# A change to a kernel

A Trainium2 kernel in raw Bass. Each change is traced through the code before it is run; then its result is given, and at the end why.

## The inputs

The reference program's inputs, by name, type and shape:

~~~text
x: float32 [32, 128, 256]
ctx_1024: float32 [32, 128, 256]
g_xattn: float32 [1]
g_ffn: float32 [1]
L0_xattn_wq_w: float32 [256, 256]
L0_xattn_wq_b: float32 [256]
L0_xattn_wk_w: float32 [256, 256]
L0_xattn_wk_b: float32 [256]
L0_xattn_wv_w: float32 [256, 256]
L0_xattn_wv_b: float32 [256]
L0_xattn_dense_w: float32 [256, 256]
L0_xattn_dense_b: float32 [256]
L0_ffn_router_w: float32 [256, 14]
L0_ffn_w1: float32 [14, 256, 512]
L0_ffn_b1: float32 [14, 512]
L0_ffn_w2: float32 [14, 512, 256]
L0_ffn_b2: float32 [14, 256]
~~~

## The kernel

This version passes the check below. Parts that the changes do not touch are left out, as marked.

~~~python
from contextlib import ExitStack
import numpy as np
import concourse.bass as bass
from concourse import mybir
P = 128
B = 32
D = 256
DC = D // P
H = 16
DH = D // H
HQ = 4
QUADS = H // HQ
RT = 32
HT = RT // DH
VB = 32
HG = H // DC
E = 14
F = 512
FC = F // P
TOK = B * P
REGION = TOK + P
HALF = P // 2
MIXED = E
FULL = (TOK // HALF - 1 - MIXED + 1) // 2
SLOTS = FULL + MIXED
R = 5
# ... lines 27 to 43 left out
HEAD_OF = [ch * HG + HT * q + v for q in range(QUADS) for ch in range(DC) for v in range(HT)]
# ... lines 45 to 55 left out
FIRST_CONSTS = P + HT
def build_constants():
# ... lines 58 to 60 left out
    blocks = {
        "ident": (p == j),
        "headmask": (p // DH) % HT == np.arange(HT)[None, :],
# ... lines 64 to 70 left out
        "token": P * np.arange(B)[None, :] + p,
# ... lines 72 to 77 left out
class Batch:
# ... lines 79 to 85 left out
    def ok(self, last=B - 1):
# ... lines 87 to 93 left out
def run_steps(eng, step):
    for t in range(12):
        step(Batch(0, t))
    with eng.Fori(3, B // 4 - 1) as i:
        for j in range(4):
            step(Batch(i, j))
    for t in range(B - 4, B + 2):
        step(Batch(t // 4, t % 4))
def transfers(s, mixed):
    return sum(1 if u < FULL else mixed for u in range(s % R, s + 1, R))
def batch(n):
    return Batch(0, n)
def flamingo_kernel(nc, x, ctxt, gates, wq, wk, wv, wd, wd_turned, bqk, bv, bd, bd_column, rw, w1b, b1, w2, consts, out):
    token_rows = nc.dram_tensor("token_rows", [TOK + P, ROW], F32, kind="Internal").ap()
    token_names = nc.dram_tensor("token_names", [NAMES, 2], I32, kind="Internal").ap()
    x_view = x.rearrange("b s d -> s b d")
    out_rows = out.rearrange("b s d -> (b s) d")
    with ExitStack() as ctx:
        def sb(name, shape, dt=F32):
            return ctx.enter_context(nc.sbuf_tensor(name, shape, dt))
        def sem(name):
            return ctx.enter_context(nc.semaphore(name))
        w_ring = sb("w_ring", [P, R, UPW])
        W2 = sb("W2", [P, E, FC, D])
        C = sb("C", [P, consts.shape[1]])
        def const(name):
            a, b = CONST_COLS[name]
            return C[:, a:b]
        ident = const("ident")
        later_bf = sb("later_bf", [P, HQ, RT], BF16)
        rows_of_bf = sb("rows_of_bf", [P, P // RT, P], BF16)
        before_bf = sb("before_bf", [P, P], BF16)
        ones_bf = sb("ones_bf", [P, P], BF16)
        rows = sb("rows", [P, 4, ROW])
        gate_raw = sb("gate_raw", [P, 2])
        gate = sb("gate", [P, 2])
        half = sb("half", [P, 1])
        logits = sb("logits", [P, 4, E])
        onehot = sb("onehot", [P, 2, E], BF16)
        pair_seen = sb("pair_seen", [P, E], BF16)
        seen = sb("seen", [P, E], BF16)
        route_max = sb("route_max", [P, 2])
        route_eq = sb("route_eq", [P, 2, E])
        route_order = sb("route_order", [P, 2, E])
        route_pick = sb("route_pick", [P, 2])
        shifted = sb("shifted", [P, 2, E])
        exp_logits = sb("exp_logits", [P, 2, E])
        exp_sum = sb("exp_sum", [P, 2])
        exp_inv = sb("exp_inv", [P, 2])
        rank_at = sb("rank_at", [P, 2, E])
        pos_f = sb("pos_f", [P, 2])
        pos = sb("pos", [P, 4], I32)
        name = sb("name", [P, 4, 2], I32)
        stats = sb("stats", [P, 4, 6])
        moments = sb("moments", [P, 4, 2])
        rstd = sb("rstd", [P, 4, 3])
        given = sb("given", [P, 4, E])
        summed = sb("summed", [P, 4, E])
        scaled = sb("scaled", [P, E])
        from_mean = sb("from_mean", [P, 2, E])
        centred = sb("centred", [P, E])
        rw_sum = sb("rw_sum", [P, E])
        rw_bias = sb("rw_bias", [P, E])
        stats2 = sb("stats2", [P, 4, 6])
        guarded2 = sb("guarded2", [P, 4, 1])
        negmax = sb("negmax", [P, 2, H])
        rsum = sb("rsum", [P, 2, H])
        rinv = sb("rinv", [P, H])
        ARENA = 17000
        arena = sb("arena", [P, ARENA])
        taken = [0]
        def part(n):
            taken[0] += n
            assert taken[0] <= ARENA, taken
            return arena[:, taken[0] - n:taken[0]]
# ... lines 169 to 188 stand in the diff
        rinv_rep = part(D)
        rinv_t = part(D)
        attn_t = part(D)
        W1 = arena[:, 0:E * DC * F].rearrange("p (e n) -> p e n", e=E)
        u_sb = arena[:, E * DC * F:E * DC * F + 2 * F].rearrange("p (r n) -> p r n", r=2)
        bd_rep = attn_t
        bv_rep = x_biased[:, 3, :].rearrange("p (c s) -> p c s", c=DC)
        g_rows = sb("g_rows", [P, R, ROW])
        g_xt = sb("g_xt", [P, 3, DC, P])
        hid_t = sb("hid_t", [P, 3, FC, P])
        g_xn = sb("g_xn", [P, 3, D])
        wd_turned_sb = hid_t[:, 0, :, :].rearrange("p f s -> p (f s)").rearrange("p (c n) -> p c n", c=DC)
        bd_spread = hid_t[:, 1, 0:DC, :]
        ones = hid_t[:, 2, 0, :]
        g_out = sb("g_out", [P, R, D])
        g_name = sb("g_name", [P, R, 2], I32)
        fetch_idx = sb("fetch_idx", [P, R], I32)
        slot_names = sb("slot_names", [P, SLOTS, 2], I32)
        slot_table = sb("slot_table", [P, 2, FULL], I32)
        half_table = sb("half_table", [P, 3, MIXED], I32)
        b1_sb = sb("b1_sb", [P, E * FC])
        slot_rows = slot_table[:, 0, :]
        slot_expert = slot_table[:, 1, :]
        half_rows = half_table[:, 0, :]
        half_expert = half_table[:, 1, :]
        fixed_rows = half_table[:, 2, :]
        t_tiles = sb("t_tiles", [P, E])[:, :]
        t_cum = sb("t_cum", [P, E])[:, :]
        t_one = sb("t_one", [P, E])[:, :]
        t_past = sb("t_past", [P, E])[:, :]
        t_key = sb("t_key", [P, E])[:, :]
        t_at = sb("t_at", [P, E + 1])[:, :]
        t_low = sb("t_low", [P, E])[:, :]
        t_left = sb("t_left", [P, E])[:, :]
        t_halves = sb("t_halves", [P, E])[:, :]
        t_fixed = sb("t_fixed", [P, E])[:, :]
        t_high = sb("t_high", [P, E])[:, :]
        t_taken = sb("t_taken", [P, E + 1])[:, :]
        t_round = sb("t_round", [P, E])[:, :]
        t_key_base = sb("t_key_base", [P, E])[:, :]
        t_e = sb("t_e", [P, 1])[:, :]
        t_c = sb("t_c", [P, 1])[:, :]
        t_row = sb("t_row", [P, 1])[:, :]
        bank = [ctx.enter_context(nc.psum_tensor(f"bank{k}", [P, 512], F32)) for k in range(8)]
        hid_bank = [bank[RING[k]] for k in range(R)]
        y_bank = [bank[k] for k in (4, 6, 4, 6, 7)]
        turned_bank = [bank[0], bank[2]]
        gates_loaded = sem("gates_loaded")
        small_loaded = sem("small_loaded")
        bqk_loaded = sem("bqk_loaded")
        ident_loaded = sem("ident_loaded")
        consts_loaded = sem("consts_loaded")
        q_w_loaded = sem("q_w_loaded")
        k_w_loaded = sem("k_w_loaded")
        v_w_loaded = sem("v_w_loaded")
        out_w_loaded = sem("out_w_loaded")
        experts_loaded = sem("experts_loaded")
        x_loaded = [sem(f"x_loaded{r}") for r in range(4)]
        c_loaded = [sem(f"c_loaded{r}") for r in range(4)]
        idle_written = sem("idle_written")
        setup_pool = sem("setup_pool")
        ones_written = sem("ones_written")
        tanh_done = sem("tanh_done")
        consts_cast = sem("consts_cast")
        bv_spread = sem("bv_spread")
        out_bias_done = sem("out_bias_done")
        router_loaded = sem("router_loaded")
        router_folded = sem("router_folded")
        router_wide = sem("router_wide")
        router_bias_done = sem("router_bias_done")
        router_ready = sem("router_ready")
        logits_scaled = sem("logits_scaled")
        given_step = sem("given_step")
# ... lines 262 to 271 left out
        x_used = sem("x_used")
# ... lines 273 to 281 left out
        scores_ready = sem("scores_ready")
# ... lines 283 to 296 left out
        attn_ready = sem("attn_ready")
# ... lines 298 to 343 left out
        def _(sp):
            def hold(sem_, value):
                wait(sp, sem_, value)
                if not isinstance(value, int):
                    sp.sem_inc(load_waits, 1)
            def load_x(b):
                hold(x_used, b.n - 3)
                hold(xn_ready, b.n - 3)
                sp.dma_start(x_in[:, b.slot, :], x_view[:, bass.ds(b.n, 1), :]
                             .rearrange("s b d -> s (b d)")).then_inc(x_loaded[b.slot], 16)
            def load_c(b):
                hold(v_done, b.n - 3)
                sp.dma_start(c_in[:, b.slot, :, :].rearrange("p c s -> p (c s)"),
                             ctxt[:, bass.ds(b.n, 1), :].rearrange("p b n -> p (b n)")
                             ).then_inc(c_loaded[b.slot], 16)
            def store(b):
                hold(rstd2_ready, b.n + 1)
                sp.dma_start(token_rows[bass.ds(b.n * P, P), :], rows[:, b.slot, :]).then_inc(row_stored[b.slot], 16)
            def load_names(r, s):
                row = sp.value_load(slot_rows[0:1, bass.ds(s, 1)], min_val=0, max_val=NAMES - P)
                sp.dma_start(slot_names[:, bass.ds(s, 1), :].rearrange("p s o -> p (s o)"), token_names[bass.ds(row, P), :]
                             ).then_inc(names_loaded[r], 16)
            def load_half_names(r, s):
                j = s - FULL
                for at, where in ((0, half_rows), (HALF, fixed_rows)):
                    row = sp.value_load(where[0:1, j:j + 1], min_val=0, max_val=NAMES - HALF)
                    sp.dma_start(slot_names[at:at + HALF, s, :], token_names[bass.ds(row, HALF), :]
                                 ).then_inc(names_loaded[r], 16)
            def load_resident(e, behind=0):
                hold(base_ready, behind)
                sp.dma_start(W1[:, e, :], w1b[e, :, 0:DC * F]).then_inc(resident_loaded[e], 16)
            def load_up(r, s):
                ex = sp.value_load(slot_expert[0:1, bass.ds(s, 1)], min_val=0, max_val=E - 1)
                sp.dma_start(w_ring[:, r, :], w1b[bass.ds(ex, 1), :, :].rearrange("e p n -> (e p) n")
                             ).then_inc(up_loaded[r], 16)
            def step(t):
                if t.ok() and not (t.static and t.n < 2):
                    load_x(t)
                    load_c(t)
                b = t.back(7)
                if b.ok():
                    store(b)
                if t.static and 5 <= t.n < 12:
                    for e in (2 * (t.n - 5), 2 * (t.n - 5) + 1):
                        sp.dma_start(W2[:, e, :, :].rearrange("p c n -> p (c n)"), w2[e]).then_inc(experts_loaded, 16)
            load_x(Batch(0, 0))
            sp.dma_start(C[:, 0:FIRST_CONSTS], consts[:, 0:FIRST_CONSTS]).then_inc(ident_loaded, 16)
            sp.dma_start(wq_sb, wq).then_inc(q_w_loaded, 16)
            load_x(Batch(0, 1))
            sp.dma_start(C[:, FIRST_CONSTS:], consts[:, FIRST_CONSTS:]).then_inc(consts_loaded, 16)
            sp.dma_start(wv_sb, wv).then_inc(v_w_loaded, 16)
            load_c(Batch(0, 1))
            sp.dma_start(wd_sb[:, :, 0:D], wd).then_inc(out_w_loaded, 16)
            sp.dma_start(rw_sb, rw).then_inc(out_w_loaded, 16)
            sp.dma_start(wd_turned_sb, wd_turned).then_inc(router_loaded, 16)
            run_steps(sp, step)
            def next_up(s):
                hold(hid_t_ready, s - R + 1)
                hold(base_ready, s - R + 1)
                load_up(s % R, s)
            for r in range(4):
                hold(name_stored[r], 16 * (EARLY_BATCHES // 4) + 16)
            hold(tables_ready, 1)
            load_names(0, 0)
            load_names(1, 1)
            load_up(0, 0)
            store(batch(27))
            load_names(2, 2)
            load_up(1, 1)
            load_names(3, 3)
            load_names(4, 4)
            load_up(2, 2)
            load_up(3, 3)
            store(batch(28))
            load_up(4, 4)
# ... lines 419 to 433 stand in the diff
                hold(name_stored[r], 16 * (B // 4) + 16)
            hold(tables_ready, 2)
# ... lines 436 to 451 stand in the diff
        def _(pool):
            pool.memset(half[:, :], -0.5)
            pool.memset(ones_bf[:, :], 1.0).then_inc(ones_written, 1)
            pool.memset(values, 0.0)
            pool.memset(seen[:, :], 0.0)
            pool.memset(ones, 1.0)
            idle_row = g_out[:, 0:2, :].rearrange("p r d -> p (r d)")[:, 0:ROW]
            no_names = g_rows.rearrange("p r d -> p (r d)").bitcast(I32)[:, 0:NAMES // P * 2]
            def blank_out():
                pool.memset(idle_row, 0.0).then_inc(setup_pool, 1)
                pool.memset(no_names, NO_TOKEN).then_inc(setup_pool, 1)
            def write_blanks():
                pool.wait_ge(setup_pool, 2)
                pool.dma_start(token_rows[TOK:TOK + P, :], idle_row).then_inc(idle_written, 16)
                blank = token_names.rearrange("(p n) o -> p (n o)", p=P)
                for r in range(4):
                    n = slice(r * NAMES // P // 2, (r + 1) * NAMES // P // 2)
                    pool.dma_start(blank[:, n], no_names[:, n]).then_inc(name_stored[r], 16)
            def hold(sem_, value):
                wait(pool, sem_, value)
                if not isinstance(value, int):
                    pool.sem_inc(pool_waits, 1)
            def guarded(var, safe, counter):
                pool.tensor_scalar(safe, var, EPS, None, ALU.add).then_inc(counter, 1)
            def inverse_std(b, safe, at, counter, done_):
                hold(counter, b.n + 1)
                pool.tensor_tensor(at, safe, half[:, :], ALU.pow).then_inc(done_, 1)
            def guarded_rows(h):
                hold(moments2_ready, h.n + 1)
                guarded(rows[:, h.slot, RSTD:ROW], guarded2[:, h.slot, :], rstd2_step)
            def inverse_rows(h):
                inverse_std(h, guarded2[:, h.slot, :], rows[:, h.slot, RSTD:ROW], rstd2_step, rstd2_ready)
            def scatter_name(b):
                pool.indirect_dma_start(
                    out=token_names, out_offset=bass.IndirectOffsetOnAxis(ap=pos[:, b.slot:b.slot + 1], axis=0),
                    in_=name[:, b.slot, :], in_offset=None).then_inc(name_stored[b.slot], 16)
            def mask_keys(n):
                hold(k_ready, n.n + 1)
                hold(scores_ready, n.n - 1)
                for ch in range(DC):
                    ins = pool.tensor_tensor(
                        k_masked[:, n.par, ch, :, :],
                        k_t[:, ch, :].rearrange("p (o s) -> p o s", o=1).to_broadcast([P, HT, P]),
                        const("headmask").rearrange("p (v o) -> p v o", o=1).to_broadcast([P, HT, P]),
                        ALU.mult)
                ins.then_inc(k_masked_ready, 1)
            def fetch(r, s, source=token_rows):
                hold(names_loaded[r], 16 * transfers(s, 2))
                pool.tensor_copy(fetch_idx[:, r:r + 1], slot_names[:, bass.ds(s, 1), 0]).then_inc(fetch_named, 1)
                hold(fetch_named, s + 1)
                pool.indirect_dma_start(
                    out=g_rows[:, r, :], out_offset=None, in_=source,
                    in_offset=bass.IndirectOffsetOnAxis(ap=fetch_idx[:, r:r + 1], axis=0)
                ).then_inc(rows_fetched[r], 16)
            def store(r, s):
                hold(idx_ready, s + 1)
                hold(out_ready, s + 1)
                pool.indirect_dma_start(
                    out=out_rows, out_offset=bass.IndirectOffsetOnAxis(ap=g_name[:, r, 0:1], axis=0),
                    in_=g_out[:, r, :], in_offset=None, bounds_check=TOK - 1, oob_is_err=False
                ).then_inc(out_stored[r], 16)
            early_rows = token_rows[0:EARLY_BATCHES * P, :]
            def fetch_behind(s):
                hold(base_ready, s + 1)
                fetch(s % R, s + R)
            def replicate(c):
                hold(rinv_ready, c.n + 1)
                for gr in range(DC):
                    ins = pool.tensor_copy(
                        rinv_rep[:, gr * P:(gr + 1) * P].rearrange("p (j e w) -> p j e w", j=HQ, e=HT),
                        rinv[:, gr * HG:(gr + 1) * HG].rearrange("p (e j o) -> p j e o", j=HQ, o=1)
                        .to_broadcast([P, HQ, HT, DH]))
                ins.then_inc(rinv_rep_ready, 1)
# ... lines 525 to 556 left out
            def step(t):
# ... lines 558 to 589 left out
                if a2.ok():
                    hold(x_loaded[a2.slot], (a2.round + 1) * 16)
                    hold(x2_ready, a2.n - 3)
                    pool.tensor_tensor(x_biased[:, a2.slot, :], x_in[:, a2.slot, :], resid_bias,
                                       ALU.add).then_inc(x_used, 1)
# ... lines 595 to 642 left out
            for r in range(4):
                hold(row_stored[r], 16 * (B // 4))
# ... lines 645 to 651 left out
        def _(act):
            act.dma_start(gate_raw[:, :], gates.to_broadcast([P, 2])).then_inc(gates_loaded, 16)
            act.dma_start(c_in[:, 0, :, :].rearrange("p c s -> p (c s)"), ctxt[:, 0, :]).then_inc(c_loaded[0], 16)
# ... lines 655 to 661 left out
            def hold(sem_, value):
                wait(act, sem_, value)
                if not isinstance(value, int):
                    act.sem_inc(scalar_waits, 1)
            def load_up(r, s):
                ex = act.value_load(slot_expert[0:1, bass.ds(s, 1)], min_val=0, max_val=E - 1)
                act.dma_start(w_ring[:, r, :], w1b[bass.ds(ex, 1), :, :].rearrange("e p n -> (e p) n")
                              ).then_inc(up_loaded[r], 16)
            def load_half(r, s):
                j = s - FULL
                ex = act.value_load(half_expert[0:1, j:j + 1], min_val=0, max_val=E - 1)
                weights = w1b[bass.ds(ex, 1), :, :].rearrange("e p n -> (e p) n")
# ... lines 674 to 683 left out
            def expert_in(s):
# ... lines 685 to 687 left out
                if s + R < FULL:
                    load_up(s % R, s + R)
                else:
                    if s + R == FULL:
# ... lines 692 to 694 left out
            def half_gelu(s):
                r, j = s % R, s - FULL
# ... lines 697 to 738 left out
            def spread_values(b):
                act.wait_ge(v_done, b.n + 1)
                wait(act, av_done, b.n - 3)
                for e_ in range(HT):
# ... lines 743 to 766 left out
            last = batch(B - 1)
# ... lines 768 to 779 left out
            for s in range(R, FULL):
                expert_in(s)
            for s in range(FULL, SLOTS):
                half_in(s)
        @block.vector
        def _(dve):
# ... lines 786 to 790 left out
                dve.tensor_copy(before_bf[:, :], const("before")).then_inc(consts_cast, 1)
# ... lines 792 to 867 left out
            def take_full():
                dve.wait_ge(slot_lines, 1)
                dve.tensor_scalar(t_high, t_cum, float(FULL - EARLY), None, ALU.min)
                dve.scalar_tensor_tensor(t_fixed, t_taken[:, 0:E], float(P), const("region"), ALU.mult, ALU.add)
                link(dve.tensor_tensor(t_low, t_cum, t_tiles, ALU.subtract))
                link(dve.tensor_scalar(t_low, t_low, float(FULL - EARLY), None, ALU.min))
# ... lines 874 to 912 left out
            def hidden(s):
                j = s - FULL
# ... lines 915 to 917 left out
            def full_slot(s):
# ... lines 919 to 921 left out
                if s == FULL - 2:
                    hidden(FULL)
# ... lines 924 to 935 left out
            def maxima(b, q):
                dve.wait_ge(scores_ready, b.n + 1)
# ... lines 938 to 945 left out
            def normed(n):
                dve.wait_ge(rstd_ready, n.n + 1)
                dve.tensor_scalar(xn[:, n.par, :], x_in[:, n.slot, :], moments[:, n.slot, 0:1], rstd[:, n.slot, 1:2],
# ... lines 949 to 956 left out
            def residual(c, at=bank[0]):
# ... lines 958 to 961 left out
                dve.wait_ge(x_used, c.n + 1)
# ... lines 963 to 987 left out
            def close_route(f, mixed):
# ... lines 989 to 1000 left out
                if not (f.static and f.n == B - 1):
# ... lines 1002 to 1039 left out
            def step(t):
# ... lines 1041 to 1077 left out
                if a2.ok():
# ... lines 1079 to 1081 left out
                    wait(dve, scores_ready, a2.n - 1)
# ... lines 1083 to 1109 left out
                if a.ok():
                    dve.wait_ge(x_loaded[a.slot], (a.round + 1) * 16)
                    dve.bn_stats(stats[:, a.slot, :], x_in[:, a.slot, :]).then_inc(stats_done, 1)
# ... lines 1113 to 1123 left out
            last = batch(B - 1)
# ... lines 1125 to 1156 left out
            norm(3, 3)
            close_route(batch(29), 32)
            finish_logits(last)
            up(3, 3)
            start_out(1, 1)
            choose(last)
            norm(4, 4)
            result(1, 1)
            up(4, 4)
            start_out(2, 2)
            take_early()
            start_out(3, 3)
            dve.wait_ge(mixed_done, 33)
            rank_copy(last).then_inc(mixed_ready, 1)
            close_route(last, 33)
            norm(0, 5)
            remaining_tiles()
            up(0, 5)
            place(t_key_base, P)
            result(2, 2)
            norm(1, 6)
            start_out(4, 4)
            table_lines(EARLY, FULL - EARLY)
            result(3, 3)
            up(1, 6)
            start_out(0, 5)
            for s in range(4, EARLY - 1):
                result(s % R, s)
                start_out((s + 2) % R, s + 2)
                norm((s + 3) % R, s + 3)
                up((s + 3) % R, s + 3)
            norm(2, 12)
            result(4, 9)
            for s in range(EARLY, FULL - 1):
                full_slot(s)
                if s == EARLY + 1:
                    take_full()
                if s == EARLY + 2:
                    half_tiles()
                if s == EARLY + 3:
                    place(t_key_base, HALF)
                if s == EARLY + 4:
                    half_lines()
            for s in range(FULL - 1, SLOTS):
                mixed_slot(s)
        @block.tensor
        def _(pe):
            def counts(at, pair):
                ins = pe.matmul(at, ones_bf[:, :], seen[:, :], start=True, stop=not pair)
                if pair:
                    for r in range(2):
                        ins = pe.matmul(at, ones_bf[:, :], onehot[:, r, :], start=False, stop=(r == 1))
                return ins
            def lines(n, which):
                pe.wait_ge(slot_columns, which)
                pe.matmul(bank[5][0:1, LINES:LINES + n], t_row, ident[:, 0:n], start=True, stop=True)
                return pe.matmul(bank[5][0:1, LINES + n:LINES + 2 * n], t_e, ident[:, 0:n], start=True, stop=True)
            def up_in(r, s, at=bank[3]):
                pe.wait_ge(gx_normed, s + 1)
                if not (isinstance(s, int) and s == 0):
                    pe.wait_ge(gx_ready, s)
                for ch in range(DC):
                    ins = pe.transpose(at[:, ch * P:(ch + 1) * P], g_xn[:, RING[r], ch * P:(ch + 1) * P], ident)
                ins.then_inc(gx_transposed, 1)
            def expert(s):
                return pe.value_load(slot_expert[0:1, bass.ds(s, 1)], min_val=0, max_val=E - 1)
            def up(r, s):
                pe.wait_ge(up_loaded[r], 16 * transfers(s, 3))
                pe.wait_ge(gx_ready, s + 1)
                for f in range(FC):
                    for ch in range(DC):
                        at = ch * F + f * P
# ... lines 1229 to 1236 stand in the diff
                    ins = pe.matmul(y_bank[r][:, 0:D], hid_t[:, RING[r], ch, :],
                                    W2[:, bass.ds(ex, 1), ch, :].rearrange("p e n -> p (e n)"),
                                    start=(ch == 0), stop=(ch == FC - 1))
                ins.then_inc(y_done, 1)
            def half_up(s):
                j = s - FULL
                pe.wait_ge(gx_ready, s + 1)
                wait(pe, hidden_ready, j)
                pe.wait_ge(up_loaded[s % R], 16 * transfers(s, 3))
                pe.wait_ge(resident_loaded[j], 16)
                for ch in range(DC):
                    cols = slice(ch * F, (ch + 1) * F)
                    pe.matmul(bank[5][0:HALF, :], g_xt[:, RING[s % R], ch, 0:HALF], w_ring[:, s % R, cols],
                              start=(ch == 0), stop=(ch == DC - 1))
                    ins = pe.matmul(bank[5][HALF:P, :], g_xt[:, RING[s % R], ch, HALF:P], W1[:, j, cols],
                                    start=(ch == 0), stop=(ch == DC - 1))
                ins.then_inc(half_hid_done, 1)
            def turn(s):
                pe.wait_ge(hidden_ready, s - FULL + 1)
# ... lines 1256 to 1265 stand in the diff
                              start=(ch == 0), stop=(ch == FC - 1))
                    ins = pe.matmul(y_bank[s % R][HALF:P, 0:D], hid_t[:, RING[s % R], ch, HALF:P], W2[:, s - FULL, ch, :],
# ... lines 1268 to 1280 stand in the diff
                    turn(s + 1)
# ... lines 1282 to 1290 stand in the diff
                        rt = slice(RT * q, RT * q + RT)
                        pe.matmul(bank[q][:, :].rearrange("p (v k) -> p v k", v=HQ)[:, :, g * RT:(g + 1) * RT],
                                  rows_of_bf[rt, g, :], later_bf[rt, :, :], start=(g == 0), stop=False)
                for ch in range(DC):
                    for q in range(QUADS):
                        rt = slice(RT * q, RT * q + RT)
                        ins = pe.matmul(bank[q][:, ch * HT * P:(ch + 1) * HT * P], q_t[rt, b.par, ch, :],
                                        k_masked[rt, b.par, ch, :, :].rearrange("p v k -> p (v k)"),
                                        start=False, stop=(ch == DC - 1))
                ins.then_inc(scores_ready, 1)
            def transpose_probs(b, q):
                pe.wait_ge(probs_ready, b.n * 4 + (q + 1))
                for v in range(HQ):
                    ins = pe.transpose(bank[4 + q % 2][:, v * P:(v + 1) * P], probs[:, q, v, :], ident)
                ins.then_inc(probs_transposed, 1)
            def attend(c):
                for q in range(QUADS):
                    g, e_ = q // HT, q % HT
                    for j in range(HQ):
                        ins = pe.matmul(bank[7][VB * j:VB * (j + 1), g * P:(g + 1) * P],
                                        values[:, c.slot, e_, g * HQ + j, :], probs_t[:, q, j, :],
                                        start=(e_ == 0), stop=(e_ == 1))
                ins.then_inc(av_done, 1)
            def fold_router():
                pe.wait_ge(router_loaded, 16)
                pe.wait_ge(v_raw_ready, 1)
                for half_ in range(DC):
                    for ch in range(DC):
                        pe.matmul(bank[7][:, half_ * E:(half_ + 1) * E], wd_turned_sb[:, ch, half_ * P:(half_ + 1) * P],
                                  rw_sb[:, ch, :], start=(ch == 0), stop=(ch == DC - 1))
                for ch in range(DC):
                    ins = pe.matmul(bank[7][:, 32:32 + E], ones, rw_sb[:, ch, :], start=(ch == 0), stop=(ch == DC - 1))
                ins.then_inc(router_folded, 1)
            def router_bias():
                pe.wait_ge(router_wide, 1)
                for ch in range(DC):
                    pe.matmul(bank[7][:, 48:48 + E], bv_rep[:, ch, :], wd_sb[:, ch, D:WIDE], start=(ch == 0), stop=False)
                for ch in range(DC):
                    ins = pe.matmul(bank[7][:, 48:48 + E], bd_spread[:, ch, :], rw_sb[:, ch, :],
                                    start=False, stop=(ch == DC - 1))
                ins.then_inc(router_bias_done, 1)
            def ranks():
                at = bank[5][:, RANK:RANK + 2 * E]
                pe.matmul(at, before_bf[:, :], onehot[:, :, :].rearrange("p r e -> p (r e)"),
                          start=True, stop=False)
                pe.matmul(at[:, E:2 * E], ones_bf[:, :], onehot[:, 0, :], start=False, stop=False)
                for r in range(2):
                    ins = pe.matmul(at[:, r * E:(r + 1) * E], ones_bf[:, :], seen[:, :],
                                    start=False, stop=(r == 1))
                return ins
            def transpose_reciprocals():
                for ch in range(DC):
                    ins = pe.transpose(bank[5][:, ch * P:(ch + 1) * P], rinv_rep[:, ch * P:(ch + 1) * P], ident)
                return ins
            def dense(c, at=bank[0]):
                for ch in range(DC):
                    pe.matmul(at[:, XLOGIT:XLOGIT + E], xh_t[:, c.back(2).slot, ch, :], rw_sb[:, ch, :],
                              start=(ch == 0), stop=(ch == DC - 1))
                pe.wait_ge(attn_ready, c.n + 1)
                for ch in range(DC):
                    ins = pe.matmul(at[:, 0:WIDE], attn_t[:, ch * P:(ch + 1) * P], wd_sb[:, ch, :],
                                    start=(ch == 0), stop=(ch == DC - 1))
                ins.then_inc(dense_done, 1)
            def step(t):
                a1, a, b, c, f = (t.back(k) for k in (1, 2, 3, 4, 6))
                def projected(at, w, src):
                    for half_ in range(DC):
                        for ch in range(DC):
                            ins = pe.matmul(bank[6][:, at + half_ * P:at + (half_ + 1) * P],
                                            w[:, ch, half_ * P:(half_ + 1) * P], src[:, ch, :],
                                            start=(ch == 0), stop=(ch == DC - 1))
                    return ins
                if b.static and b.n == 0:
# ... lines 1364 to 1410 left out
                    if b.static and b.n == 0:
                        pe.wait_ge(bv_spread, 2)
                    wait(pe, mixed_ready, t.n - 3)
                    transpose_probs(b, 1)
                if a.ok():
                    if a.static and a.n == 0:
                        pe.wait_ge(v_w_loaded, 16)
                    if a.static and a.n == 1:
                        pe.wait_ge(router_ready, 1)
                    for ch in range(DC):
                        ins = pe.matmul(bank[7][:, D:2 * D], c_in[:, a.slot, ch, :], wv_sb[:, ch, :],
                                        start=(ch == 0), stop=(ch == DC - 1))
                    ins.then_inc(v_done, 1)
                if b.ok():
                    pe.wait_ge(probs_t_vector, b.n * 2 + 1)
                    transpose_probs(b, 2)
                if a1.ok():
                    if a1.static and a1.n == 0:
                        pe.wait_ge(k_w_loaded, 16)
                    if a.ok():
                        pe.wait_ge(q_ready, a.n + 1)
                    pe.wait_ge(c_loaded[a1.slot], (a1.round + 1) * 16)
                    projected(D, wk_sb, c_in[:, a1.slot, :, :]).then_inc(k_done, 1)
                    if a1.static and a1.n == 0:
                        pe.wait_ge(ident_loaded, 16)
                    pe.wait_ge(xn_ready, a1.n + 1)
                    for ch in range(DC):
                        ins = pe.transpose(bank[6][:, ch * P:(ch + 1) * P], xn[:, a1.par, ch * P:(ch + 1) * P], ident)
                    ins.then_inc(xh_transposed, 1)
                if b.ok():
                    pe.wait_ge(probs_t_vector, b.n * 2 + 2)
                    transpose_probs(b, 3)
            def keep_warm(n):
                wide = ones_bf[:, :].rearrange("p (o k) -> p o k", o=1).to_broadcast([P, HQ, P])
                for _ in range(n):
                    pe.matmul(bank[7][:, :].rearrange("p (v k) -> p v k", v=HQ), ones_bf[:, :], wide,
                              start=True, stop=True)
            pe.wait_ge(ones_written, 1)
            keep_warm(13)
            run_steps(pe, step)
            last = batch(B - 1)
            pe.wait_ge(q_ready, B)
            pe.wait_ge(k_masked_ready, B)
            pe.wait_ge(x2_ready, 30)
            pe.wait_ge(logits_summed, 30)
            scores(last)
            pe.wait_ge(probs_t_scalar, 62)
            pe.wait_ge(rinv_rep_ready, 31)
            transpose_reciprocals().then_inc(mixed_done, 1)
            pe.wait_ge(probs_t_vector, 62)
            pe.wait_ge(v_raw_ready, B)
            attend(batch(30))
            up_in(0, 0, bank[6])
            transpose_probs(last, 0)
            pe.wait_ge(attn_ready, 31)
            dense(batch(30), bank[7])
            pe.wait_ge(mixed_ready, 31)
            transpose_probs(last, 1)
            up(0, 0)
            pe.wait_ge(probs_t_vector, 63)
            transpose_probs(last, 2)
            up_in(1, 1, bank[6])
            pe.wait_ge(probs_t_vector, 64)
            transpose_probs(last, 3)
            up(1, 1)
            up_in(2, 2)
            pe.wait_ge(probs_t_scalar, 64)
            pe.wait_ge(onehot_ready, 30)
            pe.wait_ge(seen_ready, 28)
            ranks()
            pe.wait_ge(rinv_rep_ready, B)
            transpose_reciprocals().then_inc(mixed_done, 1)
            pe.wait_ge(x2_ready, 31)
# ... lines 1484 to 1495 stand in the diff
            pe.wait_ge(onehot_ready, B)
# ... lines 1497 to 1514 stand in the diff
                    lines(MIXED, 3).then_inc(slot_lines, 1)
            for s in range(FULL - 1, SLOTS):
                mixed_slot(s)
def kernel(x, ctx_1024, g_xattn, g_ffn, L0_xattn_wq_w, L0_xattn_wq_b, L0_xattn_wk_w, L0_xattn_wk_b,
           L0_xattn_wv_w, L0_xattn_wv_b, L0_xattn_dense_w, L0_xattn_dense_b, L0_ffn_router_w,
           L0_ffn_w1, L0_ffn_b1, L0_ffn_w2, L0_ffn_b2):
    import concourse.bacc as bacc
    from concourse.bass_utils import run_bass_kernel_spmd
    def in_chunks(w):
        return np.asarray(w).reshape(-1, P, w.shape[-1]).transpose(1, 0, 2)
    def column(v):
        return np.asarray(v).reshape(-1, P).T
    def dims(slots):
        return np.concatenate([np.arange(HEAD_OF[q * HQ + j] * DH, (HEAD_OF[q * HQ + j] + 1) * DH) for q, j in slots])
    v_dims = dims([(HT * g + e, j) for e in range(HT) for g in range(DC) for j in range(HQ)])
    out_dims = dims([(HT * g + e, j) for g in range(DC) for j in range(HQ) for e in range(HT)])
    arrays = {
        "x": x,
        "ctxt": np.asarray(ctx_1024).reshape(B, P, DC, P).transpose(3, 0, 2, 1).reshape(P, B, DC * P),
        "gates": np.concatenate([np.asarray(g_xattn), np.asarray(g_ffn)]).reshape(1, 2),
        "wq": in_chunks(np.asarray(L0_xattn_wq_w).T),
        "wk": in_chunks(np.asarray(L0_xattn_wk_w).T),
        "wv": in_chunks(np.asarray(L0_xattn_wv_w).T[:, v_dims]),
        "wd": in_chunks(np.asarray(L0_xattn_dense_w).T[out_dims, :]),
        "wd_turned": in_chunks(np.asarray(L0_xattn_dense_w)[:, out_dims]),
        "bqk": np.concatenate([column(L0_xattn_wq_b), column(L0_xattn_wk_b)], axis=1),
        "bv": column(np.asarray(L0_xattn_wv_b)[out_dims]),
        "bd": np.asarray(L0_xattn_dense_b).reshape(1, D),
        "bd_column": column(L0_xattn_dense_b),
        "rw": in_chunks(L0_ffn_router_w),
        "w1b": np.concatenate([
            np.asarray(L0_ffn_w1).reshape(E, DC, P, F).transpose(0, 2, 1, 3).reshape(E, P, DC * F),
            np.asarray(L0_ffn_b1).reshape(E, FC, P).transpose(0, 2, 1),
            np.broadcast_to(np.asarray(L0_ffn_b2).reshape(E, 1, D), (E, P, D))], axis=2),
        "b1": np.asarray(L0_ffn_b1).reshape(E, FC, P).transpose(2, 0, 1).reshape(P, E * FC),
        "w2": np.asarray(L0_ffn_w2).reshape(E, FC, P, D).transpose(0, 2, 1, 3).reshape(E, P, FC * D),
        "consts": build_constants(),
    }
    arrays = {name: np.ascontiguousarray(a) for name, a in arrays.items()}
    nc = bacc.Bacc("TRN2", target_bir_lowering=False, num_devices=1)
    aps = [nc.dram_tensor(name, a.shape, mybir.dt.from_np(a.dtype), kind="ExternalInput").ap()
           for name, a in arrays.items()]
    out = nc.dram_tensor("out", (B, P, D), F32, kind="ExternalOutput").ap()
    flamingo_kernel(nc, *aps, out)
    r = run_bass_kernel_spmd(nc, [arrays], core_ids=[0])
    return r.results[0]["out"]
~~~

## The check

Each version is built for the chip and then run in the instruction-level simulator with its race detector on. The run must end, and the outputs must be finite and agree with the reference within bounds. A version can fail by a data race, a semaphore race, a deadlock, NaN or inf, wrong values, a read of memory that it has not written, or a refusal by the build. The simulator fills memory that was never written with NaN and refuses most reads of bytes that still belong to an earlier tile.

## Change 1, to the kernel above

~~~diff
--- before.py
+++ after.py
@@ -169,20 +169,20 @@
         wq_sb = part(DC * D).rearrange("p (c n) -> p c n", c=DC)
         wk_sb = part(DC * D).rearrange("p (c n) -> p c n", c=DC)
         wv_sb = part(DC * D).rearrange("p (c n) -> p c n", c=DC)
+        xn = part(2 * D).rearrange("p (r d) -> p r d", r=2)
+        x_in = part(4 * D).rearrange("p (r d) -> p r d", r=4)
+        c_in = part(4 * D).rearrange("p (r c s) -> p r c s", r=4, c=DC)
+        k_masked = part(2 * DC * HT * P).rearrange("p (r c v s) -> p r c v s", r=2, c=DC, v=HT)
         wd_sb = part(DC * WIDE).rearrange("p (c n) -> p c n", c=DC)
         rw_sb = part(DC * E).rearrange("p (c n) -> p c n", c=DC)
         bqk_sb = part(2 * DC)
         bv_sb = part(DC)
         bd_cols = part(DC)
         resid_bias = part(D)
-        x_in = part(4 * D).rearrange("p (r d) -> p r d", r=4)
-        c_in = part(4 * D).rearrange("p (r c s) -> p r c s", r=4, c=DC)
         x_biased = part(4 * D).rearrange("p (r d) -> p r d", r=4)
-        xn = part(2 * D).rearrange("p (r d) -> p r d", r=2)
         xh_t = part(4 * D).rearrange("p (r c s) -> p r c s", r=4, c=DC)
         q_t = part(2 * D).rearrange("p (r c s) -> p r c s", r=2, c=DC)
         k_t = part(D).rearrange("p (c s) -> p c s", c=DC)
-        k_masked = part(2 * DC * HT * P).rearrange("p (r c v s) -> p r c v s", r=2, c=DC, v=HT)
         values = part(4 * H * VB).rearrange("p (r e h w) -> p r e h w", r=4, e=HT, h=HG)
         probs = part(QUADS * HQ * P).rearrange("p (q v k) -> p q v k", q=QUADS, v=HQ)
         probs_t = part(QUADS * HQ * P).rearrange("p (q v s) -> p q v s", q=QUADS, v=HQ)
@@ -419,15 +419,20 @@
             for k in range(R):
                 hold(names_loaded[k], 16)
                 load_names(k, R + k)
+            hold(scores_ready, B)
+            hold(x_used, B)
+            load_resident(0)
+            load_resident(1)
             store(batch(29))
+            load_resident(2)
+            load_resident(3)
             store(batch(30))
             next_up(5)
+            load_resident(4)
             next_up(6)
             store(batch(31))
             hold(x2_ready, B)
             sp.dma_start(b1_sb[:, :], b1).then_inc(b1_loaded, 16)
-            for e in range(3):
-                load_resident(e)
             for s in range(7, EARLY):
                 next_up(s)
             for r in range(4):
@@ -436,16 +441,15 @@
             for s in range(EARLY, FULL):
                 hold(names_loaded[s % R], 16 * (s // R))
                 load_names(s % R, s)
-            load_resident(3, 11)
-            load_resident(4, 15)
+            load_resident(5, 10)
+            load_resident(6, 13)
+            load_resident(7, 16)
             hold(tables_ready, 3)
             for s in range(FULL, SLOTS):
                 hold(names_loaded[s % R], 16 * transfers(s - R, 2))
                 load_half_names(s % R, s)
-            load_resident(5, 19)
-            load_resident(6, 23)
-            for e in range(7, E):
-                load_resident(e, 26 + 3 * (e - 7) // 2)
+            for e in range(8, E):
+                load_resident(e, 19 + 5 * (e - 8) // 2)
             for k in range(SLOTS - R, SLOTS):
                 sp.wait_ge(out_stored[k % R], 16 * (k // R + 1))
         @block.gpsimd
@@ -1229,8 +1233,7 @@
                         ins = pe.matmul(hid_bank[r][:, f * P:(f + 1) * P], w_ring[:, r, at:at + P], g_xt[:, RING[r], ch, :],
                                         start=(ch == 0), stop=(ch == DC - 1))
                 ins.then_inc(hid_done, 1)
-            def down(r, s):
-                ex = expert(s)
+            def down(r, s, ex):
                 pe.wait_ge(hid_t_ready, s + 1)
                 wait(pe, out_ready, s - 1)
                 for ch in range(FC):
@@ -1256,10 +1259,11 @@
                 for ch in range(FC):
                     ins = pe.transpose(turned_bank[s % 2][:, ch * P:(ch + 1) * P], u_sb[:, s % 2, ch * P:(ch + 1) * P], ident)
                 ins.then_inc(hid_turned, 1)
-            def half_down(s):
+            def half_expert_of(s):
+                return pe.value_load(half_expert[0:1, s - FULL:s - FULL + 1], min_val=0, max_val=E - 1)
+            def half_down(s, ex):
                 pe.wait_ge(hid_t_ready, s + 1)
                 pe.wait_ge(out_ready, s - 1)
-                ex = pe.value_load(half_expert[0:1, s - FULL:s - FULL + 1], min_val=0, max_val=E - 1)
                 for ch in range(FC):
                     pe.matmul(y_bank[s % R][0:HALF, 0:D], hid_t[:, RING[s % R], ch, 0:HALF],
                               W2[:, bass.ds(ex, 1), ch, :].rearrange("p e n -> p (e n)"),
@@ -1268,13 +1272,15 @@
                                     start=(ch == 0), stop=(ch == FC - 1))
                 ins.then_inc(y_done, 1)
             def full_slot(s):
+                ex = expert(s)
                 up_in((s + 2) % R, s + 2)
                 up((s + 1) % R, s + 1)
                 if s == FULL - 2:
                     half_up(FULL)
                     up_in((s + 3) % R, s + 3)
-                down(s % R, s)
+                down(s % R, s, ex)
             def mixed_slot(s):
+                ex = expert(s) if s < FULL else half_expert_of(s)
                 if s + 2 < SLOTS:
                     half_up(s + 2)
                 if s + 1 < SLOTS:
@@ -1282,9 +1288,9 @@
                 if s + 3 < SLOTS:
                     up_in((s + 3) % R, s + 3)
                 if s < FULL:
-                    down(s % R, s)
+                    down(s % R, s, ex)
                 else:
-                    half_down(s)
+                    half_down(s, ex)
             def scores(b):
                 for g in range(P // RT):
                     for q in range(QUADS):
@@ -1484,12 +1490,12 @@
             pe.wait_ge(logits_summed, 31)
             attend(last)
             pe.wait_ge(experts_loaded, 16 * E)
-            down(0, 0)
+            down(0, 0, expert(0))
             pe.wait_ge(attn_ready, B)
             dense(last, bank[7])
             up(2, 2)
             up_in(3, 3)
-            down(1, 1)
+            down(1, 1, expert(1))
             up(3, 3)
             up_in(4, 4)
             pe.wait_ge(mixed_ready, 32)
@@ -1497,18 +1503,21 @@
             pe.wait_ge(seen_ready, 30)
             ranks().then_inc(mixed_done, 1)
             counts(bank[7][:, 0:E], pair=True).then_inc(counts_done, 1)
-            down(2, 2)
+            down(2, 2, expert(2))
             up(4, 4)
+            ex = expert(3)
             up_in(0, 5)
-            down(3, 3)
+            down(3, 3, ex)
             up(0, 5)
             lines(FULL - EARLY, 2).then_inc(slot_lines, 1)
+            ex = expert(4)
             up_in(1, 6)
             for s in range(4, EARLY - 1):
-                down(s % R, s)
+                down(s % R, s, ex)
                 up((s + 2) % R, s + 2)
+                ex = expert(s + 1)
                 up_in((s + 3) % R, s + 3)
-            down(4, 9)
+            down(4, 9, ex)
             for s in range(EARLY, FULL - 1):
                 full_slot(s)
                 if s == EARLY + 4:
~~~

### Trace

1. Hunks in order.
- Arena: `xn`, `x_in`, `c_in`, `k_masked` move up behind `wv_sb`; `wd_sb` through `k_t` shift.
- SP tail: new waits on `scores_ready` and `x_used`; residents 0 to 4 go out among the stores of batches 29 to 31; the loop for residents 0 to 2 after `x2_ready` goes.
- SP later: residents 5 to 13 get new `base_ready` thresholds, three of them before `hold(tables_ready, 3)`.
- PE: `down` and `half_down` take `ex` from the caller; `value_load` of `slot_expert` or `half_expert` runs earlier in `full_slot`, `mixed_slot` and the unrolled tail.

2. Layout, in fp32 columns. HT = 32/16 = 2. `wq_sb` 0-512, `wk_sb` 512-1024, `wv_sb` 1024-1536, `xn` 1536-2048, `x_in` 2048-3072, `c_in` 3072-4096, `k_masked` (2·2·2·128 = 1024) 4096-5120, then `wd_sb`. `W1[:, e, :]` is columns 1024e to 1024e+1024. Expert 0 covers wq and wk, 1 covers wv and xn, 2 x_in, 3 c_in, 4 k_masked, exactly. Every moved buffer stood before `values`, so `values`, `probs`, `probs_t` and `u_sb` keep their columns and the total is unchanged.

3. Are experts 0 and 1 written while PE still reads the projections? SP waits `hold(scores_ready, B)`. `scores` ends in one `then_inc(scores_ready, 1)`, so 32 means `scores(last)` finished. That call stands after `run_steps(pe, step)`, whose last t is 33; there a1.n = 31 was handled at t = 32 and a.n = 31 at t = 33, so the wk projection, the xn transposes and the wv matmuls of batch 31 are earlier on PE. The q projection sits in omitted lines, but `pe.wait_ge(q_ready, B)` precedes the scores. The Trainium skill's TensorE page says matmuls complete in program order, so the last increment covers them all. The weight DMAs were waited for by PE (`q_w_loaded`, `k_w_loaded`, `v_w_loaded`). No overlap remains there.

4. Is `xn` still being written by the vector engine? PE did `pe.wait_ge(xn_ready, a1.n + 1)` before its transposes, so the batch 31 write precedes `scores_ready` 32.

5. `x_in`, expert 2. The printed readers are `bn_stats`, `normed` and the Pool add. The Pool add increments `x_used` once per batch, so `hold(x_used, B)` needs all 32. `normed` is covered through `xn_ready` 32 as in step 4, and `bn_stats` for batch 31 precedes `normed` through the stats chain. The reuse rule in `load_x` names just `x_used` and `xn_ready`, which agrees with this list; omitted readers are not guessed at. The inbound DMAs were waited for through `x_loaded` by the readers. Both required counters lie behind the new hold.

6. `c_in` and `k_masked`, experts 3 and 4. PE alone reads `c_in` in the printed lines; each slot's `c_loaded` is waited for before the k projection, and v follows on PE. `k_masked` is written by Pool, with `k_masked_ready` waited to B by PE, and read in `scores`. The same `scores_ready` 32 closes both, and `load_resident(4)` comes later still.

7. Can the new SP wait hang? Behind it stand `store(29)`, `store(30)`, `next_up(5)`, `next_up(6)` and `store(31)`. `scores(last)` needs `q_ready` B, `k_masked_ready` B, `x2_ready` 30 and `logits_summed` 30. All x and context loads were sent by the end of `run_steps`. The row slot of batch 31 depends on `store(27)`, sent earlier. Names 0 to 9 and up weights 0 to 4 are sent before the hold too, so early fetches on Pool or norms on the vector engine are supplied. `x_used` 32 comes from Pool's step with `hold(x2_ready, 28)`, also upstream. Only the final `hold(row_stored[r], 16 * (B // 4))` visibly needs store 29, and it stands after Pool's steps. Parts of those streams are left out; the printed ones show no cycle.

8. Thresholds. FULL = (64 − 1 − 14 + 1)//2 = 25, SLOTS = 39; the vector tail's `result(4, 9)` puts EARLY at 10. The increments of `base_ready` are not printed; `fetch_behind` and `next_up` use s+1 as "slot s's fetched row and ring entry consumed", so `start_out(s)` is its likely source. Expert 5 waits 10, 6 waits 13, 7 waits 16. Does 16, ahead of the half names, block? Slot 15 uses names already sent (`range(EARLY, FULL)` reaches 24) and its up weights come from ACT. The early loop ends with `start_out(10)` and `full_slot(10)` follows, so slot 15 starts about `full_slot(14)`, before `half_lines` after s = 14. The first half name, for slot 25, is wanted by a fetch only once base reaches 21. No circle.

9. Last residents: `19 + 5 * (e - 8) // 2` gives 19, 21, 24, 26, 29, 31. Expert 8 serves slot 33, whose `half_up` is in `mixed_slot(31)`; expert 13 serves slot 38, in `mixed_slot(36)`, with base 31 needing slot 30 only. All thresholds are reached before they are demanded.

10. Are experts 5 to 13 written too early? They cover 5120-14336: `wd_sb`, `rw_sb`, `bqk_sb`, `bv_sb`, `bd_cols`, `resid_bias`, `x_biased`, `xh_t`, `q_t`, `k_t`, `values`, `probs`, part of `probs_t`. SP passed `hold(x2_ready, B)` first, so the residual of batch 31 is done; it needs `dense(last)`, which on PE follows `attend(last)` and all transposes of `probs`. `u_sb` starts at 14336, beyond W1. Removing the loop for 0 to 2 removes no wait that 5 to 13 rely on.

11. PE `value_load`s. Early: `expert(3)`, `expert(4)`, then `expert(s + 1)` for s = 4..8 gives 5..9. `down(4, 4)` uses ex 4; the s = 8 trip uses 8 and leaves 9 for `down(4, 9, ex)`. Each index matches its slot. These entries belong to the first table, already read before by `expert(0)` after `up_loaded`, which follows SP's `hold(tables_ready, 1)`.

12. `full_slot(10)` now reads entry 10 before `up(11)`. Who orders it after the second table? The s = 8 trip ran `up_in(1, 11)`, waiting `gx_normed` 12; the vector engine does `norm` 11 after `table_lines(EARLY, ...)` in its stream. `up(10)` also waited for weights that ACT picked from entry 10. The table write thus precedes the read, as far as the omitted `table_lines` body allows.

13. `mixed_slot(25)` reads `half_expert` first. `full_slot(23)` called `half_up(25)`, waiting `up_loaded[0]` at `transfers(25, 3)`, whose transfer comes from ACT's `load_half` after a read of that half table. Slot 24 takes `expert(24)` since 24 < FULL. The value is held over `half_up`, `turn` and `up_in`, none of which loads a register in its printed lines, so one live expert at a time is modest pressure. The W2 operand shape is unchanged.

14. Weighing. No fault is found. The riskiest new access is the DMA of resident 2 over `x_in` while the last batches are in flight; `hold(x_used, B)` with `hold(scores_ready, B)` closes it. The residual risk lies in unprinted readers of the moved buffers and unprinted waits on SP's delayed stores. The forecast is a pass.

Verdict before the run: it passes the check (chance of passing: 87 in 100).

### Result

The version passed the check. It also gave the right result on a Trainium2 chip.

## Why change 1 passed

A near version failed with a data race:

~~~text
RaceCondition: Single-core race (core 0)
WRITE(arena) without proper synchronization with prior op READ(arena) which is PE instruction #2483, but this WRITE is only synchronized with PE instructions through #2478. The current op is SDMA packets on HWDGE queue of SP (qSPDynamicHW) engines 0,1,2,3,4,5,6,7,8,9,10,11,12,13,14,15 (#136 on engine 0).
Prior Instruction I-8691 :  PE Matmult wait:S[attn_ready]>=32 out=[dt.float32@bank7_set+272:[[512, 128], [1, 14]]] in=[dt.float32@arena_set+5660:[[17000, 128], [1, 14]], dt.float32@arena_set+7232:[[17000, 128], [1, 128]]] start_tensor_calc=True stop_tensor_calc=False tile_size=(128, 128) tile_position=(0, 0) 
[cut]
~~~

From that version to this one:

~~~diff
--- before.py
+++ after.py
@@ -430,5 +430,4 @@
             next_up(5)
             load_resident(4)
-            load_resident(5)
             next_up(6)
             store(batch(31))
@@ -443,6 +442,7 @@
                 hold(names_loaded[s % R], 16 * (s // R))
                 load_names(s % R, s)
-            load_resident(6, 11)
-            load_resident(7, 14)
+            load_resident(5, 10)
+            load_resident(6, 13)
+            load_resident(7, 16)
             hold(tables_ready, 3)
             for s in range(FULL, SLOTS):
@@ -450,5 +450,5 @@
                 load_half_names(s % R, s)
             for e in range(8, E):
-                load_resident(e, 17 + 3 * (e - 8))
+                load_resident(e, 19 + 5 * (e - 8) // 2)
             for k in range(SLOTS - R, SLOTS):
                 sp.wait_ge(out_stored[k % R], 16 * (k // R + 1))
~~~

The easiest place to break is resident 5. With `c_in` and `k_masked` moved forward, experts 0 to 4 cover columns 0-5120, all retired once `hold(scores_ready, B)` and `hold(x_used, B)` pass. Expert 5 covers 5120-6144, which includes `wd_sb` and `rw_sb`, and `dense(last)` still reads both.

Here `load_resident(5, 10)` stands after `hold(x2_ready, B)`. The residual of the last batch needs the `dense(last)` output, so that read is finished; the `x2_ready` increment itself is left out.

The near version put `load_resident(5)` right after `load_resident(4)`, before that hold and with a trivial threshold of 0. Its message names the read: a matmul waiting `attn_ready` >= 32, writing bank7+272, reading 14 columns at arena+5660. `k_masked` ends at 5120 and that operand starts 540 columns later, which fits `rw_sb` behind `wd_sb`: the first matmul of `dense(last, bank[7])`. Only PE instructions through #2478 were ordered before the write, and the read is #2483. The message gives only the SP queue, but column 5660 lies in expert 5's block alone, so the writer is resident 5.

The deciding rule comes from the message: a DMA write needs a semaphore path from the last reader when that reader is an instruction of another engine. The scores-based hold comes from a point on PE earlier than `dense(last)`.

The trace in hindsight. The forecast was right. Step 10 decided it: experts 5 to 13 stand behind `hold(x2_ready, B)`, whose residual needs `dense(last)`. The near run breaks exactly that order. Steps 2 to 6 rightly limit the early residents to columns 0-5120, where scores and `x_used` suffice.

Recounted and holding: FULL 25, SLOTS 39, the thresholds 19, 21, 24, 26, 29, 31, and the `ex` indices. Step 14 ranks resident 2 over `x_in` as riskiest, while the near run failed beyond 5120.

Steps 5, 7, 8 and 12 rest partly on left-out lines: other readers of `x_in`, the streams behind SP's hold, the source of `base_ready`, the body of `table_lines`. The pass settles these doubts for the run made.

To carry over. When resident weights are prefetched over retired buffers, work out the columns of each block and check that the hold before its DMA follows the last reader of every buffer in it; a hold on scores does not cover the dense weights read later.
